# A change to a kernel

A Trainium2 kernel in raw Bass. Each change is traced through the code before it is run; then its result is given, and at the end why.

## The inputs

From the reference program:

~~~python
kernel_name = 'mk_dlrm_tower_d1_rec_r8_937e51'
~~~

The reference program's inputs, by name, type and shape:

~~~text
r_dense_features: float32 [512, 128]
ids: int32 [512, 26]
tbl_0: float32 [1250, 128]
tbl_1: float32 [1000, 128]
tbl_2: float32 [1250, 128]
tbl_3: float32 [125000, 128]
tbl_4: float32 [12500, 128]
tbl_5: float32 [1250, 128]
tbl_6: float32 [1000, 128]
tbl_7: float32 [1000, 128]
tbl_8: float32 [12500, 128]
tbl_9: float32 [12500, 128]
tbl_10: float32 [1000, 128]
tbl_11: float32 [1250, 128]
tbl_12: float32 [12500, 128]
tbl_13: float32 [1000, 128]
tbl_14: float32 [12500, 128]
tbl_15: float32 [1000, 128]
tbl_16: float32 [1000, 128]
tbl_17: float32 [1250, 128]
tbl_18: float32 [12500, 128]
tbl_19: float32 [12500, 128]
tbl_20: float32 [1250, 128]
tbl_21: float32 [1000, 128]
tbl_22: float32 [1000, 128]
tbl_23: float32 [12500, 128]
tbl_24: float32 [1000, 128]
tbl_25: float32 [1000, 128]
W_top1: float32 [607, 512]
b_top1: float32 [512]
W_top2: float32 [512, 256]
b_top2: float32 [256]
W_top3: float32 [256, 1]
~~~

## The kernel

This version passes the check below.

~~~python
from contextlib import ExitStack
from itertools import combinations
import numpy as np
import concourse.bass as bass
from concourse import mybir
ALU = mybir.AluOpType
ACT = mybir.ActivationFunctionType
F32 = mybir.dt.float32
F32R = mybir.dt.float32r
I32 = mybir.dt.int32
U32 = mybir.dt.uint32
P = 128
BATCH, DIM, TABLES = 512, 128, 26
TILES = BATCH // P
FEATURES = TABLES + 1
H1, H2 = 512, 256
ROWS = [1250, 1000, 1250, 125000, 12500, 1250, 1000, 1000, 12500, 12500, 1000, 1250, 12500,
        1000, 12500, 1000, 1000, 1250, 12500, 12500, 1250, 1000, 1000, 12500, 1000, 1000]
ONEHOT = [1, 6, 7, 10, 13, 15, 16, 21, 22, 24, 25]
GATHERED = [t for t in range(TABLES) if t not in ONEHOT]
NOH, NG = len(ONEHOT), len(GATHERED)
CHUNKS = 8
PADDED_ROWS = P * CHUNKS
PARTS = 2
SLOT_FEATURE = [1 + t for t in ONEHOT] + [1 + t for t in GATHERED] + [0]
DENSE_SLOT = FEATURES - 1
AGAIN = [DENSE_SLOT] + [DENSE_SLOT - 4 + g for g in range(4)]
SLOTS = FEATURES + len(AGAIN)
VECTORS = 12
SINGLES = FEATURES - 2 * VECTORS
SINGLES_AT = 9
QUADS = P // 4
UNITS = [(0, 8), (8, 8), (16, 8), (24, 8)]
BLOCKS = 3
CLASSES = VECTORS // BLOCKS
SCALAR_MOVES = (2, 3)
GROUP = 4
GROUPS = [list(range(g, min(g + GROUP, NG - GROUP) if g < NG - GROUP else NG)) for g in (NG - GROUP, *range(0, NG - GROUP, GROUP))]
RING = 4
GROUP_BEHIND = {1: 1, 3: 1, 5: 1, 7: 1, 8: 1, 9: 1}
EARLY_GROUPS = sum(GROUP_BEHIND.values())
WARM_UP = 7
HALVES = 2
SPREAD_REGION = {"vector": 0, "scalar": 1}
EARLY_REGION = 1
SCALAR_SPREADS = 2
SCALAR_CHUNKS = 1
FILL = 10
REST = 256
RESTING_TILES = 2
LATE_TILE = TILES - 1
FINE = (LATE_TILE,)
BIAS_BY_TENSOR = (LATE_TILE,)
PARTS_OF_H1 = [[(0, 1), (2, 3)]] * (TILES - 1) + [[(0, 1), (2,), (3,)]]
def halves_of(t):
    return 1 if t in FINE else 2
def cast_pieces(i):
    return HALVES if i == 0 else 1
def cast_number(i, piece):
    return sum(cast_pieces(k) for k in range(i)) + piece
def vector_of(slot):
    return SINGLES_AT + slot if slot < SINGLES else (slot - SINGLES) // 2
def plan_pairs():
    rows_of = [[f] + [FEATURES + n for n, g in enumerate(AGAIN) if g == f] for f in range(FEATURES)]
    pair_at = {}
    def place(pair, seen):
        for a, b in (pair, pair[::-1]):
            for r in rows_of[a]:
                cell = (r, vector_of(b))
                if cell in seen:
                    continue
                seen.add(cell)
                if cell not in pair_at or place(pair_at[cell][0], seen):
                    pair_at[cell] = (pair, b)
                    return True
        return False
    for pair in combinations(range(FEATURES), 2):
        assert place(pair, set())
    return pair_at
PAIR_AT = plan_pairs()
def plan_steps():
    groups = [("group", t, g) for t in range(TILES) for g in range(len(GROUPS))]
    def take(n):
        out = groups[:n]
        del groups[:n]
        return out
    steps = [("bcast", 0), ("bcast", 1), ("fill",), ("cast", 0, 0), ("mark", 0, 0), ("low", 0, 0), ("cast", 0, 1), ("mark", 0, 1), ("low", 0, 1)]
    steps += [("cast", 1, 0), ("mark", 1, 0), ("low", 1, 0), ("mark", 1, 1)]
    for i in range(NOH):
        n = i + 2
        if n < NOH:
            steps.append(("cast", n, 0))
        steps.append(("onehot", i))
        if i % 2 or i == NOH - 1:
            steps.append(("pair", i // 2))
        if i == NOH - 1:
            steps.append(("pair_rest", i // 2))
        if n < NOH:
            steps += [("bcast", n), ("mark", n, 0), ("low", n, 0), ("mark", n, 1)]
        if i == 0:
            steps.append(("dense",))
        steps += take(GROUP_BEHIND.get(i, 0))
    def gram(t, u):
        return [("gram", t, u)]
    def grams(t):
        return [("gram", t, u) for u in range(len(UNITS))]
    def moves(t, parts=range(4)):
        return [("moves", t, j) for j in parts]
    def layer1(t):
        return [step for part in range(len(PARTS_OF_H1[t])) for step in (("head", t, part), ("layer1", t, part))]
    def heads(t):
        return [("head", t, part) for part in range(len(PARTS_OF_H1[t]))]
    def products(t):
        return [("layer1", t, part) for part in range(len(PARTS_OF_H1[t]))]
    steps += gram(0, 0) + take(1) + gram(0, 1) + take(1) + gram(0, 2) + gram(0, 3) + [("sum",)] + moves(0)
    steps += grams(1) + moves(1) + layer1(0) + take(4) + [("layer2", 0)] + grams(2)
    steps += moves(2) + layer1(1) + take(1) + [("layer2", 1)] + take(1) + layer1(2) + [("layer2", 2)] + take(1)
    steps += [("bias", 3)] + heads(3) + take(1)
    steps += [("group_rest", *steps[-1][1:])] + grams(3) + moves(3)
    return steps + products(3) + [("layer2", 3), ("turn",)]
STEPS = plan_steps()
USES = [s for s in STEPS if s[0] in ("onehot", "group", "layer1", "layer2", "turn")]
USE = {s: n for n, s in enumerate(USES)}
LAST_PAIR = ("pair", (NOH - 1) // 2)
LAST_GROUP = ("group", LATE_TILE, len(GROUPS) - 1)
def evicted_by(s):
    if s[0] == "pair_rest":
        return ("vector",)
    if s[0] in ("dense", "pair", "group_rest", "turn"):
        return ("scalar",)
    if s[0] == "group":
        return ("vector",) if s[1] > 1 and s[2] in (0, 2) else ("scalar",)
    if s[0] == "layer1":
        return ("vector",) if s[2] == 1 else ("scalar",)
    return ("vector",) if s[0] == "layer2" else ()
EVICTIONS = {engine: [s for s in STEPS if engine in evicted_by(s)] for engine in ("scalar", "vector")}
def evictions_until(engine, s):
    return EVICTIONS[engine].index(s) + 1
def early_group(s):
    return s[0] == "group" and s[1] * len(GROUPS) + s[2] < EARLY_GROUPS
def late_group(s):
    return s[0] == "group" and s[1] == LATE_TILE and s[2] >= len(GROUPS) - 2
def first_touches():
    touched = [("layer1" if s[0] == "head" else "layer2", *s[1:]) if s[0] in ("head", "bias") else s for s in STEPS]
    return list(dict.fromkeys(s for s in touched if s in USE))
def plan_banks():
    bank_of, ring = {}, 0
    for s in first_touches():
        if early_group(s) or late_group(s):
            bank_of[s] = ("gram", (s[1] * len(GROUPS) + s[2]) % 2)
        else:
            bank_of[s] = ("ring", ring % RING)
            ring += 1
    emptied_by, holder = {}, {}
    for s in first_touches():
        if late_group(s):
            continue
        if bank_of[s] in holder:
            before = holder[bank_of[s]]
            if before[0] == "onehot":
                before = ("pair", before[1] // 2)
            if before in (LAST_PAIR, LAST_GROUP):
                before = (f"{before[0]}_rest", *before[1:])
            emptied_by[s] = before
        holder[bank_of[s]] = s
    return bank_of, emptied_by
BANK_OF, FREED_WITH = plan_banks()
def build(nc, dense_t, dense_qj_t, masks, ids_cols, ids_rows, tables, w_pairs, w_dense_a, w_dense_b, b1, w2, b2, w3, out):
    ctx = ExitStack()
    with ctx:
        def sb(name, shape, dt=F32):
            return ctx.enter_context(nc.sbuf_tensor(name, shape, dt))
        def sem(name):
            return ctx.enter_context(nc.semaphore(name))
        idx = sb("idx", [P, TILES * TABLES], I32)
        ids_in = sb("ids_in", [NOH, BATCH], I32)
        ids_r = sb("ids_r", [NOH, BATCH], F32R)
        pick = sb("pick", [NOH, NOH], F32R)
        row = sb("row", [P, CHUNKS])
        minus_row = sb("minus_row", [P, CHUNKS])
        ident = sb("ident", [P, P])
        warm = sb("warm", [P, 2])
        rest = sb("rest", [P, REST])
        gath = sb("gath", [P, LATE_TILE, NG, DIM])
        xT = sb("xT", [P, TILES, QUADS, 4, SLOTS])
        table = sb("table", [P, 3, CHUNKS * DIM])
        parts = sb("parts", [P, 2, PARTS, CHUNKS * DIM], F32R)
        distance = sb("distance", [P, 2, BATCH])
        ids_bc = sb("ids_bc", [P, 2, BATCH], I32)
        onehot = sb("onehot", [P, 2, CHUNKS, BATCH], F32R)
        overlaid = sb("overlaid", [P, VECTORS + SINGLES], I32)
        stage = sb("stage", [P, 2, 2, VECTORS, QUADS])
        pairs = sb("pairs", [P, 2, BLOCKS, P])
        wp = sb("wp", [P, BLOCKS, H1])
        wd = sb("wd", [P, 3, H1])
        denseT = sb("denseT", [P, BATCH])
        dense_qj = sb("dense_qj", [P, BATCH])
        b1_sb = sb("b1_sb", [P, H1 // P])
        w2_sb = sb("w2_sb", [P, H1 // P, H2])
        b2_bc = sb("b2_bc", [P, H2])
        ones = sb("ones", [1, P])
        w3_bc = sb("w3_bc", [P, H2])
        h1T = sb("h1T", [P, 2, H1 // P, P])
        h2 = sb("h2", [P, H2])
        h2w = sb("h2w", [P, H2])
        y = sb("y", [P, TILES])
        y_rows = sb("y_rows", [TILES, P])
        bank = [ctx.enter_context(nc.psum_tensor(f"bank{i}", [P, 2, 512], F32)) for i in range(RING // 2)]
        gram = [ctx.enter_context(nc.psum_tensor(f"gram{i}", [P, 2, 512], F32)) for i in range(len(UNITS) // 2)]
        idx_loaded = sem("idx_loaded")
        ids_loaded = sem("ids_loaded")
        ids_rounded = sem("ids_rounded")
        pick_ready = sem("pick_ready")
        bcast_full = {"scalar": sem("bcast_full_for_scalar"), "vector": sem("bcast_full_for_vector")}
        ids_bc_loaded = [sem(f"ids_bc_loaded{i}") for i in range(NOH)]
        table_loaded = [sem(f"table_loaded{i}") for i in range(NOH)]
        denseT_loaded = sem("denseT_loaded")
        dense_qj_loaded = sem("dense_qj_loaded")
        warm_zeroed = sem("warm_zeroed")
        wd_loaded = sem("wd_loaded")
        wp_loaded = sem("wp_loaded")
        b1_loaded = sem("b1_loaded")
        w2_loaded = sem("w2_loaded")
        b2_loaded = sem("b2_loaded")
        w3_loaded = sem("w3_loaded")
        rows_in = [[sem(f"rows_in{p}_{g}") for g in range(len(GROUPS))] for p in range(TILES)]
        rested = sem("rested")
        ident_zeroed = sem("ident_zeroed")
        ident_ready = sem("ident_ready")
        row_ready = sem("row_ready")
        minus_row_ready = sem("minus_row_ready")
        odd_overlaid = sem("odd_overlaid")
        wd_summed = sem("wd_summed")
        distance_ready = sem("distance_ready")
        onehots_ready = {"scalar": sem("onehots_by_scalar"), "vector": sem("onehots_by_vector")}
        high_ready = sem("high_ready")
        parts_ready = sem("parts_ready")
        bank_full = sem("bank_full")
        freed = {"scalar": sem("freed_by_scalar"), "vector": sem("freed_by_vector")}
        gram_full = sem("gram_full")
        base_copied = sem("base_copied")
        masks_loaded = sem("masks_loaded")
        staged = sem("staged")
        moved = {"scalar": sem("moved_by_scalar"), "vector": sem("moved_by_vector")}
        ones_ready = sem("ones_ready")
        biased = sem("biased")
        y_turned = sem("y_turned")
        y_stored = sem("y_stored")
        block = ctx.enter_context(nc.Block())
        def gathered(t, s):
            if t < LATE_TILE:
                return gath[:, t, s, :]
            return table[:, s // CHUNKS, s % CHUNKS * DIM:(s % CHUNKS + 1) * DIM]
        def bank_at(s):
            where, n = BANK_OF[s]
            if where == "ring":
                return bank[n // 2][:, n % 2, :]
            return gram[EARLY_REGION][:, n, :]
        @block.sync
        def _(sp):
            sp.dma_start(idx[:], ids_cols).then_inc(idx_loaded, 16)
            def load_table(i):
                if i >= 3:
                    sp.wait_ge(parts_ready, cast_number(i - 2, 0))
                sp.dma_start(table[:, i % 3, :], tables[ONEHOT[i]].rearrange("(p c) d -> p (c d)", c=CHUNKS)
                             ).then_inc(table_loaded[i], 16)
            def spread_ids(i):
                if i >= SCALAR_SPREADS + 2:
                    sp.wait_ge(onehots_ready["scalar"], HALVES * SCALAR_CHUNKS * (i - 1))
                sp.dma_start(ids_bc[:, i % 2, :], ids_rows[i:i + 1, :].broadcast_to([P, BATCH])
                             ).then_inc(ids_bc_loaded[i], 16)
            load_table(0)
            load_table(1)
            spread_ids(2)
            load_table(2)
            sp.dma_start(dense_qj[:], dense_qj_t).then_inc(dense_qj_loaded, 16)
            for i in range(3, NOH):
                load_table(i)
                spread_ids(i)
            sp.dma_start(denseT[:], dense_t).then_inc(denseT_loaded, 16)
            sp.dma_start(wd[:, 0, :], w_dense_a).then_inc(wd_loaded, 16)
            sp.dma_start(wd[:, 1, :], w_dense_b).then_inc(wd_loaded, 16)
            sp.dma_start(overlaid[:], masks).then_inc(masks_loaded, 16)
            sp.dma_start(wp[:], w_pairs).then_inc(wp_loaded, 16)
            sp.dma_start(b1_sb[:], b1).then_inc(b1_loaded, 16)
            sp.dma_start(w2_sb[:], w2).then_inc(w2_loaded, 16)
            sp.dma_start(b2_bc[:], b2.broadcast_to([P, H2])).then_inc(b2_loaded, 16)
            sp.dma_start(w3_bc[:], w3.broadcast_to([P, H2])).then_inc(w3_loaded, 16)
            sp.wait_ge(y_turned, 1)
            sp.dma_start(out.rearrange("(t p) o -> t (p o)", t=TILES), y_rows[:]).then_inc(y_stored, 16)
            sp.wait_ge(y_stored, 16)
        @block.gpsimd
        def _(pool):
            nc.gpsimd.memset(ident[:], 0.0).then_inc(ident_zeroed, 1)
            pool.wait_ge(ident_zeroed, 1)
            nc.gpsimd.affine_select(out=ident[:], in_=ident[:], compare_op=ALU.not_equal, fill=1.0, base=0,
                                    pattern=[[-1, P]], channel_multiplier=1).then_inc(ident_ready, 1)
            nc.gpsimd.iota(row[:], [[1, CHUNKS]], base=0, channel_multiplier=CHUNKS,
                           allow_small_or_imprecise_dtypes=True).then_inc(row_ready, 1)
            nc.gpsimd.iota(minus_row[:], [[-1, CHUNKS]], base=0, channel_multiplier=-CHUNKS,
                           allow_small_or_imprecise_dtypes=True).then_inc(minus_row_ready, 1)
            pool.wait_ge(idx_loaded, 16)
            for t in range(TILES):
                if t == LATE_TILE:
                    pool.wait_ge(parts_ready, cast_number(NOH, 0))
                for g, group in enumerate(GROUPS):
                    for s in group:
                        nc.gpsimd.indirect_dma_start(
                            gathered(t, s), None, tables[GATHERED[s]],
                            bass.IndirectOffsetOnAxis(
                                idx[:, t * TABLES + GATHERED[s]:t * TABLES + GATHERED[s] + 1].bitcast(U32), 0),
                        ).then_inc(rows_in[t][g], 16)
                    if t < RESTING_TILES:
                        nc.gpsimd.memset(rest[:], 0.0).then_inc(rested, 1)
                        pool.wait_ge(rested, len(GROUPS) * t + g + 1)
        def unit_columns(s, slots, vectors):
            _, t, u = s
            first_quad, quads = UNITS[u]
            n = halves_of(t)
            return (stage[:, t % 2, 0:n, vectors, first_quad:first_quad + quads],
                    gram[u // 2][:, u % 2, 0:quads * n * FEATURES].rearrange("p (q j c) -> p j c q", j=n, c=FEATURES
                                                                             )[:, :, slots, :])
        def overlay_mask(columns, halves, quads):
            n = columns.stop - columns.start
            return overlaid[:, columns].unsqueeze(1).unsqueeze(3).broadcast_to([P, halves, n, quads])
        def bcast_bank(i, engine):
            return gram[SPREAD_REGION[engine]][:, i % 2, :]
        def scalar_ids(i):
            return bcast_bank(i, "scalar") if i < SCALAR_SPREADS else ids_bc[:, i % 2, :]
        def half_chunks(half):
            n = CHUNKS // HALVES
            chunks = list(range(half * n, half * n + n))
            return chunks[:n - SCALAR_CHUNKS], chunks[n - SCALAR_CHUNKS:]
        def cast_columns(i, piece):
            n = CHUNKS * DIM // cast_pieces(i)
            return slice(piece * n, piece * n + n)
        def moves(s, classes):
            _, t, j = s
            for k in classes:
                yield (pairs[32 * k:32 * k + 32, t % 2, :, QUADS * j:QUADS * j + QUADS],
                       stage[32 * j:32 * j + 32, t % 2, j % halves_of(t), BLOCKS * k:BLOCKS * k + BLOCKS, :])
        def pair_slots(s, first_tile, tiles):
            first = 2 * s[1]
            both = min(2, NOH - first)
            n = slice(first_tile * P, (first_tile + tiles) * P)
            return (xT[:, first_tile:first_tile + tiles, :, :, first:first + both].rearrange("p t q j s -> p (t q j) s"),
                    bank[s[1] % (RING // 2)][:, 0:both, n].rearrange("p s n -> p n s"))
        def group_slots(s, first_quad, quads):
            _, t, g = s
            n = len(GROUPS[g])
            firsts = [NOH + GROUPS[g][0]]
            if firsts[0] in AGAIN:
                firsts.append(FEATURES + AGAIN.index(firsts[0]))
            for s0 in firsts:
                yield (xT[:, t, first_quad:first_quad + quads, :, s0:s0 + n].rearrange("p q j s -> p (q j) s"),
                       bank_at(s)[:, 0:n * P].rearrange("p (s n) -> p n s", s=n)[:, 4 * first_quad:4 * (first_quad + quads), :])
        def hidden(s):
            _, t, part = s
            for n, c in enumerate(PARTS_OF_H1[t][part]):
                yield h1T[:, t % 2, c, :], bank_at(s)[:, n * P:(n + 1) * P], b1_sb[:, c:c + 1]
        @block.scalar
        def _(act):
            act.dma_start(ids_in[:], ids_rows).then_inc(ids_loaded, 16)
            act.wait_ge(warm_zeroed, 1)
            nc.scalar.activation(warm[:, 1:2], warm[:, 0:1], ACT.Abs)
            act.wait_ge(minus_row_ready, 1)
            for s in STEPS:
                if s in USE and "scalar" in evicted_by(s):
                    act.wait_ge(bank_full, USE[s] + 1)
                if s[0] == "cast":
                    _, i, piece = s
                    act.wait_ge(table_loaded[i], 16)
                    if i >= 2:
                        act.wait_ge(bank_full, USE[("onehot", i - 2)] + 1)
                    c = cast_columns(i, piece)
                    nc.scalar.copy(parts[:, i % 2, 0, c], table[:, i % 3, c]).then_inc(high_ready, 1)
                elif s[0] == "mark":
                    _, i, half = s
                    if half == 0:
                        if i < SCALAR_SPREADS:
                            act.wait_ge(bcast_full["scalar"], i + 1)
                        else:
                            act.wait_ge(ids_bc_loaded[i], 16)
                    for k, c in enumerate(half_chunks(half)[1]):
                        n = (HALVES * i + half) * SCALAR_CHUNKS + k
                        if n >= 2:
                            act.wait_ge(onehots_ready["scalar"], n - 1)
                        nc.scalar.activation(distance[:, n % 2, :], scalar_ids(i), ACT.Abs,
                                             bias=minus_row[:, c:c + 1]).then_inc(distance_ready, 1)
                        act.wait_ge(distance_ready, n + 1)
                        nc.scalar.activation(onehot[:, i % 2, c, :], distance[:, n % 2, :], ACT.Relu, bias=1.0,
                                             scale=-1.0).then_inc(onehots_ready["scalar"], 1)
                elif s[0] == "gram":
                    n = len(UNITS) * s[1] + s[2]
                    act.wait_ge(gram_full, n + 1)
                    t, u = s[1:]
                    if t >= 2 and u == 0:
                        act.wait_ge(moved["vector"], t - 1)
                    dst, src = unit_columns(s, slice(SINGLES, FEATURES, 2), slice(0, VECTORS))
                    nc.scalar.copy(dst, src).then_inc(base_copied, 1)
                elif s[0] == "moves":
                    _, t, j = s
                    if j == 0:
                        if t >= 2:
                            act.wait_ge(bank_full, USE[("layer1", t - 2, 1)] + 1)
                        act.wait_ge(staged, len(UNITS) * (t + 1))
                    for dst, src in moves(s, SCALAR_MOVES):
                        last = nc.scalar.copy(dst, src)
                    if j == 3:
                        last.then_inc(moved["scalar"], 1)
                elif s[0] == "layer1" and "scalar" in evicted_by(s):
                    if s == ("layer1", 0, 0):
                        act.wait_ge(b1_loaded, 16)
                    if s[1] >= 2:
                        act.wait_ge(bank_full, USE[("layer2", s[1] - 2)] + 1)
                    for dst, src, bias in hidden(s):
                        last = nc.scalar.activation(dst, src, ACT.Relu, bias=bias)
                    last.then_inc(freed["scalar"], 1)
                elif s[0] == "turn":
                    nc.scalar.copy(y_rows[:], bank_at(s)[0:TILES, 0:P]).then_inc(y_turned, 1)
                elif s[0] == "dense":
                    act.wait_ge(dense_qj_loaded, 16)
                    nc.scalar.copy(xT[:, :, :, :, DENSE_SLOT:DENSE_SLOT + 2].rearrange("p t q j s -> p (t q j) s"),
                                   dense_qj[:].unsqueeze(2).broadcast_to([P, BATCH, 2])).then_inc(freed["scalar"], 1)
                elif s[0] == "pair":
                    act.wait_ge(bank_full, USE[("onehot", min(2 * s[1] + 1, NOH - 1))] + 1)
                    dst, src = pair_slots(s, 0, TILES // 2 if s == LAST_PAIR else TILES)
                    nc.scalar.copy(dst, src).then_inc(freed["scalar"], 1)
                elif s[0] == "group" and "scalar" in evicted_by(s):
                    for dst, src in group_slots(s, 0, QUADS // 2 if s == LAST_GROUP else QUADS):
                        last = nc.scalar.copy(dst, src)
                    last.then_inc(freed["scalar"], 1)
                elif s[0] == "group_rest":
                    for dst, src in group_slots(LAST_GROUP, QUADS // 2, QUADS // 2):
                        last = nc.scalar.copy(dst, src)
                    last.then_inc(freed["scalar"], 1)
        @block.vector
        def _(dve):
            nc.vector.memset(warm[:], 0.0).then_inc(warm_zeroed, 1)
            nc.vector.memset(ones[:], 1.0).then_inc(ones_ready, 1)
            dve.wait_ge(ident_ready, 1)
            nc.vector.tensor_copy(pick[:], ident[0:NOH, 0:NOH]).then_inc(pick_ready, 1)
            dve.wait_ge(ids_loaded, 16)
            nc.vector.tensor_copy(ids_r[:], ids_in[:]).then_inc(ids_rounded, 1)
            dve.wait_ge(row_ready, 1)
            for s in STEPS:
                if s in USE and "vector" in evicted_by(s):
                    dve.wait_ge(bank_full, USE[s] + 1)
                if s[0] == "low":
                    _, i, piece = s
                    dve.wait_ge(high_ready, cast_number(i, piece) + 1)
                    c = cast_columns(i, piece)
                    nc.vector.tensor_tensor(parts[:, i % 2, 1, c], table[:, i % 3, c],
                                            parts[:, i % 2, 0, c].bitcast(F32), ALU.subtract).then_inc(parts_ready, 1)
                elif s[0] == "mark":
                    _, i, half = s
                    if half == 0:
                        dve.wait_ge(bcast_full["vector"], i + 1)
                    chunks = half_chunks(half)[0]
                    c = slice(chunks[0], chunks[-1] + 1)
                    nc.vector.tensor_tensor(
                        onehot[:, i % 2, c, :],
                        bcast_bank(i, "vector").unsqueeze(1).broadcast_to([P, len(chunks), BATCH]),
                        row[:, c].unsqueeze(2).broadcast_to([P, len(chunks), BATCH]), ALU.is_equal
                    ).then_inc(onehots_ready["vector"], 1)
                elif s[0] == "gram":
                    n = len(UNITS) * s[1] + s[2]
                    if n == 0:
                        dve.wait_ge(masks_loaded, 16)
                    t, u = s[1:]
                    dve.wait_ge(base_copied, n + 1)
                    quads = UNITS[u][1]
                    dst, src = unit_columns(s, slice(SINGLES + 1, FEATURES, 2), slice(0, VECTORS))
                    nc.vector.copy_predicated(dst, overlay_mask(slice(0, VECTORS), halves_of(t), quads), src).then_inc(odd_overlaid, 1)
                    dve.wait_ge(odd_overlaid, n + 1)
                    dst, src = unit_columns(s, slice(0, SINGLES), slice(SINGLES_AT, SINGLES_AT + SINGLES))
                    nc.vector.copy_predicated(dst, overlay_mask(slice(VECTORS, VECTORS + SINGLES), halves_of(t), quads), src
                                              ).then_inc(staged, 1)
                elif s[0] == "moves":
                    _, t, j = s
                    if j == 0:
                        if t >= 2:
                            dve.wait_ge(bank_full, USE[("layer1", t - 2, 1)] + 1)
                        dve.wait_ge(staged, len(UNITS) * (t + 1))
                    for dst, src in moves(s, [k for k in range(CLASSES) if k not in SCALAR_MOVES]):
                        last = nc.vector.tensor_copy(dst, src)
                    if j == 3:
                        last.then_inc(moved["vector"], 1)
                elif s[0] == "layer1" and "vector" in evicted_by(s):
                    if s == ("layer1", 0, 1):
                        dve.wait_ge(b1_loaded, 16)
                    if s[1] >= 2:
                        dve.wait_ge(bank_full, USE[("layer2", s[1] - 2)] + 1)
                    for dst, src, bias in hidden(s):
                        last = nc.vector.tensor_scalar(dst, src, bias, 0.0, ALU.add, ALU.max)
                    last.then_inc(freed["vector"], 1)
                elif s[0] == "layer2":
                    t = s[1]
                    if t == 0:
                        dve.wait_ge(w3_loaded, 16)
                    else:
                        dve.wait_ge(freed["vector"], evictions_until("vector", ("layer2", t - 1)))
                    before_relu = bank_at(s)[:, 0:H2]
                    if t not in BIAS_BY_TENSOR:
                        if t == 0:
                            dve.wait_ge(b2_loaded, 16)
                        before_relu = h2[:]
                        nc.vector.tensor_tensor(h2[:], bank_at(s)[:, 0:H2], b2_bc[:], ALU.add).then_inc(biased, 1)
                        dve.wait_ge(biased, t + 1)
                    nc.vector.scalar_tensor_tensor(out=h2w[:], in0=before_relu, scalar=0.0, in1=w3_bc[:],
                                                   op0=ALU.max, op1=ALU.mult, accum_out=y[:, t:t + 1]
                                                   ).then_inc(freed["vector"], 1)
                elif s[0] == "pair_rest":
                    dve.wait_ge(freed["scalar"], evictions_until("scalar", LAST_PAIR))
                    dst, src = pair_slots(LAST_PAIR, TILES // 2, TILES // 2)
                    nc.vector.tensor_copy(dst, src).then_inc(freed["vector"], 1)
                elif s[0] == "group" and "vector" in evicted_by(s):
                    for dst, src in group_slots(s, 0, QUADS):
                        last = nc.vector.tensor_copy(dst, src)
                    last.then_inc(freed["vector"], 1)
                elif s[0] == "sum":
                    dve.wait_ge(wd_loaded, 32)
                    nc.vector.tensor_tensor(wd[:, 2, :], wd[:, 0, :], wd[:, 1, :], ALU.add).then_inc(wd_summed, 1)
        @block.tensor
        def _(pe):
            def wait_evicted(engine, s):
                pe.wait_ge(freed[engine], evictions_until(engine, s))
            def wait_slots(t, u):
                groups = [("group", t, g) for g in range(len(GROUPS))]
                for engine, evictions in EVICTIONS.items():
                    last = [s for s in evictions if s[0] in ("dense", "pair") or s in groups or
                            (s[0] == "pair_rest" and t >= TILES // 2) or
                            (s[0] == "group_rest" and t == LATE_TILE and UNITS[u][0] >= QUADS // 2)]
                    if last:
                        wait_evicted(engine, last[-1])
            pe.wait_ge(ident_ready, 1)
            for _ in range(WARM_UP):
                nc.tensor.transpose(bank[0][:, 0, 0:P], ident[:], ident[:])
            for s in STEPS:
                if s in USE:
                    dst = bank_at(s)
                    if s in FREED_WITH and s[0] != "layer1" and s != ("layer2", LATE_TILE):
                        for engine in evicted_by(FREED_WITH[s]):
                            wait_evicted(engine, FREED_WITH[s])
                if s[0] == "bcast":
                    i = s[1]
                    if i == 0:
                        pe.wait_ge(pick_ready, 1)
                        pe.wait_ge(ids_rounded, 1)
                    for engine in ("vector", "scalar") if i < SCALAR_SPREADS else ("vector",):
                        nc.tensor.matmul(bcast_bank(i, engine), pick[:, i:i + 1].broadcast_to([NOH, P]),
                                         ids_r[:], start=True, stop=True).then_inc(bcast_full[engine], 1)
                if s[0] == "fill":
                    for _ in range(FILL):
                        nc.tensor.transpose(bank[0][:, 0, 0:P], ident[:], ident[:])
                if s[0] == "onehot":
                    i = s[1]
                    for c in range(CHUNKS):
                        if c % (CHUNKS // HALVES) == 0:
                            half = HALVES * i + c // (CHUNKS // HALVES)
                            pe.wait_ge(onehots_ready["scalar"], SCALAR_CHUNKS * (half + 1))
                            pe.wait_ge(onehots_ready["vector"], half + 1)
                            piece = c // (CHUNKS // HALVES)
                            if piece < cast_pieces(i):
                                pe.wait_ge(parts_ready, cast_number(i, piece) + 1)
                        for part in range(PARTS):
                            last = nc.tensor.matmul(dst, parts[:, i % 2, part, c * DIM:(c + 1) * DIM],
                                                    onehot[:, i % 2, c, :],
                                                    start=(c == 0 and part == 0),
                                                    stop=(c == CHUNKS - 1 and part == PARTS - 1))
                    last.then_inc(bank_full, 1)
                elif s[0] == "group":
                    _, t, g = s
                    if late_group(s):
                        pe.wait_ge(staged, len(UNITS) * t)
                    pe.wait_ge(rows_in[t][g], 16 * len(GROUPS[g]))
                    for n, slot in enumerate(GROUPS[g]):
                        last = nc.tensor.transpose(dst[:, n * P:(n + 1) * P], gathered(t, slot), ident[:])
                    last.then_inc(bank_full, 1)
                elif s[0] == "gram":
                    _, t, u = s
                    n = len(UNITS) * t + u
                    wait_slots(t, u)
                    first_quad, quads = UNITS[u]
                    if t == 0 and u // 2 == EARLY_REGION:
                        wait_evicted("scalar", [s for s in EVICTIONS["scalar"] if early_group(s)][-1])
                    if t >= 1:
                        pe.wait_ge(staged, n - len(UNITS) + 1)
                    n = halves_of(t)
                    for q in range(quads):
                        for j in range(0, 4, n):
                            items = xT[:, t, first_quad + q, j:j + n, :]
                            last = nc.tensor.matmul(
                                gram[u // 2][32 * j:32 * (j + n), u % 2, q * n * FEATURES:(q + 1) * n * FEATURES],
                                items, items[:, :, 0:FEATURES], start=True, stop=True)
                    last.then_inc(gram_full, 1)
                elif s[0] == "bias":
                    pe.wait_ge(b2_loaded, 16)
                    pe.wait_ge(ones_ready, 1)
                    for engine in evicted_by(FREED_WITH[("layer2", s[1])]):
                        wait_evicted(engine, FREED_WITH[("layer2", s[1])])
                    nc.tensor.matmul(bank_at(("layer2", s[1]))[:, 0:H2], ones[:], b2_bc[0:1, :], start=True, stop=False)
                elif s[0] == "head":
                    _, t, part = s
                    if (t, part) == (0, 0):
                        pe.wait_ge(wd_summed, 1)
                        pe.wait_ge(denseT_loaded, 16)
                    dst = bank_at(("layer1", t, part))
                    for engine in evicted_by(FREED_WITH[("layer1", t, part)]):
                        wait_evicted(engine, FREED_WITH[("layer1", t, part)])
                    for n, c in enumerate(PARTS_OF_H1[t][part]):
                        nc.tensor.matmul(dst[:, n * P:(n + 1) * P], wd[:, 2, c * P:(c + 1) * P],
                                         denseT[:, t * P:(t + 1) * P], start=(n == 0), stop=False,
                                         skip_group_check=True)
                elif s[0] == "layer1":
                    _, t, part = s
                    if t == 0:
                        pe.wait_ge(wp_loaded, 16)
                    for engine in moved:
                        pe.wait_ge(moved[engine], t + 1)
                    for n, c in enumerate(PARTS_OF_H1[t][part]):
                        for r in range(BLOCKS):
                            last = nc.tensor.matmul(dst[:, n * P:(n + 1) * P], wp[:, r, c * P:(c + 1) * P],
                                                    pairs[:, t % 2, r, :], start=False,
                                                    stop=(r == BLOCKS - 1), skip_group_check=True)
                    last.then_inc(bank_full, 1)
                elif s[0] == "layer2":
                    t = s[1]
                    if t == 0:
                        pe.wait_ge(w2_loaded, 16)
                    for part, blocks in enumerate(PARTS_OF_H1[t]):
                        wait_evicted(evicted_by(("layer1", t, part))[0], ("layer1", t, part))
                        for c in blocks:
                            last = nc.tensor.matmul(dst[:, 0:H2], h1T[:, t % 2, c, :], w2_sb[:, c, :],
                                                    start=(c == 0 and t not in BIAS_BY_TENSOR),
                                                    stop=(c == H1 // P - 1))
                    last.then_inc(bank_full, 1)
                elif s[0] == "turn":
                    wait_evicted("vector", ("layer2", TILES - 1))
                    nc.tensor.matmul(dst[0:TILES, 0:P], y[:], ident[:], start=True, stop=True).then_inc(bank_full, 1)
def pair_rows():
    first = np.cumsum([0] + [FEATURES - 1 - f for f in range(FEATURES - 1)])
    rows = np.full((P, BLOCKS), -1)
    for (r, m), (pair, _) in PAIR_AT.items():
        lo, hi = sorted(SLOT_FEATURE[slot] for slot in pair)
        rows[32 * (m // BLOCKS) + r, m % BLOCKS] = DIM + first[lo] + hi - lo - 1
    assert sorted(rows[rows >= 0]) == list(range(DIM, DIM + FEATURES * (FEATURES - 1) // 2))
    return rows
def overlay_masks():
    slots = list(range(SINGLES + 1, FEATURES, 2)) + list(range(SINGLES))
    masks = np.zeros((SLOTS, len(slots)), np.int32)
    for (r, m), (_, column) in PAIR_AT.items():
        if column in slots:
            masks[r, slots.index(column)] = 1
    return np.tile(masks, (4, 1))
def kernel(**inputs):
    import concourse.bacc as bacc
    from concourse.bass_utils import run_bass_kernel_spmd
    w1 = np.asarray(inputs["W_top1"])
    ids = np.asarray(inputs["ids"])
    rows = pair_rows()
    w_pairs = np.zeros((P, BLOCKS, H1), w1.dtype)
    w_pairs[rows >= 0] = w1[rows[rows >= 0]]
    arrays = {
        "dense_t": np.asarray(inputs["r_dense_features"]).T,
        "dense_qj": np.asarray(inputs["r_dense_features"]).reshape(TILES, 4, QUADS, DIM).transpose(3, 0, 2, 1
                                                                                              ).reshape(DIM, BATCH),
        "masks": overlay_masks(),
        "ids_cols": ids.reshape(TILES, 4, QUADS, TABLES).transpose(2, 1, 0, 3).reshape(P, TILES * TABLES),
        "ids_rows": ids.T[ONEHOT].reshape(NOH, TILES, 4, QUADS).transpose(0, 1, 3, 2).reshape(NOH, BATCH),
        **{f"tbl_{t}": np.asarray(inputs[f"tbl_{t}"]) for t in GATHERED},
        **{f"tbl_{t}": np.pad(np.asarray(inputs[f"tbl_{t}"]), ((0, PADDED_ROWS - ROWS[t]), (0, 0))) for t in ONEHOT},
        "w_pairs": w_pairs,
        "w_dense_a": w1[:DIM],
        "w_dense_b": w1[-DIM:],
        "b1": np.asarray(inputs["b_top1"]).reshape(H1 // P, P).T,
        "w2": np.asarray(inputs["W_top2"]).reshape(H1 // P, P, H2).transpose(1, 0, 2),
        "b2": np.asarray(inputs["b_top2"]).reshape(1, H2),
        "w3": np.asarray(inputs["W_top3"]).reshape(1, H2),
    }
    arrays = {f"in_{k}": np.ascontiguousarray(v) for k, v in arrays.items()}
    nc = bacc.Bacc("TRN2", target_bir_lowering=False, num_devices=1)
    aps = {k[3:]: nc.dram_tensor(k, v.shape, mybir.dt.from_np(v.dtype), kind="ExternalInput").ap()
           for k, v in arrays.items()}
    out = nc.dram_tensor("out", (BATCH, 1), F32, kind="ExternalOutput").ap()
    build(nc, aps["dense_t"], aps["dense_qj"], aps["masks"], aps["ids_cols"], aps["ids_rows"], [aps[f"tbl_{t}"] for t in range(TABLES)],
          aps["w_pairs"], aps["w_dense_a"], aps["w_dense_b"], aps["b1"], aps["w2"], aps["b2"], aps["w3"], out)
    return run_bass_kernel_spmd(nc, [arrays], core_ids=[0]).results[0]["out"]
~~~

## The check

Each version is built for the chip and then run in the instruction-level simulator with its race detector on. The run must end, and the outputs must be finite and agree with the reference within bounds. A version can fail by a data race, a semaphore race, a deadlock, NaN or inf, wrong values, a read of memory that it has not written, or a refusal by the build. The simulator fills memory that was never written with NaN and refuses most reads of bytes that still belong to an earlier tile.

## Change 1, to the kernel above

~~~diff
--- before.py
+++ after.py
@@ -37,7 +37,7 @@
 GROUP = 4
 GROUPS = [list(range(g, min(g + GROUP, NG - GROUP) if g < NG - GROUP else NG)) for g in (NG - GROUP, *range(0, NG - GROUP, GROUP))]
 RING = 4
-GROUP_BEHIND = {1: 1, 3: 1, 5: 1, 7: 1, 8: 1, 9: 1}
+GROUP_BEHIND = {1: 1, 3: 1, 5: 1, 7: 1, 8: 1, 9: 1, NOH - 1: 2}
 EARLY_GROUPS = sum(GROUP_BEHIND.values())
 WARM_UP = 7
 HALVES = 2
@@ -49,15 +49,10 @@
 REST = 256
 RESTING_TILES = 2
 LATE_TILE = TILES - 1
-FINE = (LATE_TILE,)
 BIAS_BY_TENSOR = (LATE_TILE,)
 PARTS_OF_H1 = [[(0, 1), (2, 3)]] * (TILES - 1) + [[(0, 1), (2,), (3,)]]
-def halves_of(t):
-    return 1 if t in FINE else 2
-def cast_pieces(i):
-    return HALVES if i == 0 else 1
-def cast_number(i, piece):
-    return sum(cast_pieces(k) for k in range(i)) + piece
+def direct_chunks(i):
+    return CHUNKS // HALVES if i == 0 else 0
 def vector_of(slot):
     return SINGLES_AT + slot if slot < SINGLES else (slot - SINGLES) // 2
 def plan_pairs():
@@ -84,24 +79,22 @@
         out = groups[:n]
         del groups[:n]
         return out
-    steps = [("bcast", 0), ("bcast", 1), ("fill",), ("cast", 0, 0), ("mark", 0, 0), ("low", 0, 0), ("cast", 0, 1), ("mark", 0, 1), ("low", 0, 1)]
-    steps += [("cast", 1, 0), ("mark", 1, 0), ("low", 1, 0), ("mark", 1, 1)]
+    steps = [("bcast", 0), ("bcast", 1), ("fill",), ("mark", 0, 0), ("cast", 0), ("mark", 0, 1), ("low", 0)]
+    steps += [("cast", 1), ("mark", 1, 0), ("low", 1), ("mark", 1, 1)]
     for i in range(NOH):
         n = i + 2
         if n < NOH:
-            steps.append(("cast", n, 0))
+            steps.append(("cast", n))
         steps.append(("onehot", i))
         if i % 2 or i == NOH - 1:
             steps.append(("pair", i // 2))
         if i == NOH - 1:
             steps.append(("pair_rest", i // 2))
         if n < NOH:
-            steps += [("bcast", n), ("mark", n, 0), ("low", n, 0), ("mark", n, 1)]
+            steps += [("bcast", n), ("mark", n, 0), ("low", n), ("mark", n, 1)]
         if i == 0:
             steps.append(("dense",))
         steps += take(GROUP_BEHIND.get(i, 0))
-    def gram(t, u):
-        return [("gram", t, u)]
     def grams(t):
         return [("gram", t, u) for u in range(len(UNITS))]
     def moves(t, parts=range(4)):
@@ -112,11 +105,10 @@
         return [("head", t, part) for part in range(len(PARTS_OF_H1[t]))]
     def products(t):
         return [("layer1", t, part) for part in range(len(PARTS_OF_H1[t]))]
-    steps += gram(0, 0) + take(1) + gram(0, 1) + take(1) + gram(0, 2) + gram(0, 3) + [("sum",)] + moves(0)
-    steps += grams(1) + moves(1) + layer1(0) + take(4) + [("layer2", 0)] + grams(2)
-    steps += moves(2) + layer1(1) + take(1) + [("layer2", 1)] + take(1) + layer1(2) + [("layer2", 2)] + take(1)
-    steps += [("bias", 3)] + heads(3) + take(1)
-    steps += [("group_rest", *steps[-1][1:])] + grams(3) + moves(3)
+    steps += grams(0) + [("sum",)] + moves(0) + grams(1) + take(2) + layer1(0) + take(2) + moves(1)
+    steps += [("layer2", 0)] + grams(2) + moves(2) + layer1(1) + take(1) + [("layer2", 1)] + take(1) + layer1(2)
+    steps += take(1) + [("bias", 3)] + take(1)
+    steps += [("group_rest", *steps[-1][1:])] + grams(3) + moves(3) + [("layer2", 2)] + heads(3)
     return steps + products(3) + [("layer2", 3), ("turn",)]
 STEPS = plan_steps()
 USES = [s for s in STEPS if s[0] in ("onehot", "group", "layer1", "layer2", "turn")]
@@ -235,6 +227,7 @@
         onehots_ready = {"scalar": sem("onehots_by_scalar"), "vector": sem("onehots_by_vector")}
         high_ready = sem("high_ready")
         parts_ready = sem("parts_ready")
+        direct_done = sem("direct_done")
         bank_full = sem("bank_full")
         freed = {"scalar": sem("freed_by_scalar"), "vector": sem("freed_by_vector")}
         gram_full = sem("gram_full")
@@ -261,7 +254,9 @@
             sp.dma_start(idx[:], ids_cols).then_inc(idx_loaded, 16)
             def load_table(i):
                 if i >= 3:
-                    sp.wait_ge(parts_ready, cast_number(i - 2, 0))
+                    sp.wait_ge(parts_ready, i - 2)
+                    if direct_chunks(i - 3):
+                        sp.wait_ge(direct_done, 1)
                 sp.dma_start(table[:, i % 3, :], tables[ONEHOT[i]].rearrange("(p c) d -> p (c d)", c=CHUNKS)
                              ).then_inc(table_loaded[i], 16)
             def spread_ids(i):
@@ -302,7 +297,7 @@
             pool.wait_ge(idx_loaded, 16)
             for t in range(TILES):
                 if t == LATE_TILE:
-                    pool.wait_ge(parts_ready, cast_number(NOH, 0))
+                    pool.wait_ge(parts_ready, NOH)
                 for g, group in enumerate(GROUPS):
                     for s in group:
                         nc.gpsimd.indirect_dma_start(
@@ -316,13 +311,12 @@
         def unit_columns(s, slots, vectors):
             _, t, u = s
             first_quad, quads = UNITS[u]
-            n = halves_of(t)
-            return (stage[:, t % 2, 0:n, vectors, first_quad:first_quad + quads],
-                    gram[u // 2][:, u % 2, 0:quads * n * FEATURES].rearrange("p (q j c) -> p j c q", j=n, c=FEATURES
+            return (stage[:, t % 2, :, vectors, first_quad:first_quad + quads],
+                    gram[u // 2][:, u % 2, 0:quads * 2 * FEATURES].rearrange("p (q j c) -> p j c q", j=2, c=FEATURES
                                                                              )[:, :, slots, :])
-        def overlay_mask(columns, halves, quads):
+        def overlay_mask(columns, quads):
             n = columns.stop - columns.start
-            return overlaid[:, columns].unsqueeze(1).unsqueeze(3).broadcast_to([P, halves, n, quads])
+            return overlaid[:, columns].unsqueeze(1).unsqueeze(3).broadcast_to([P, 2, n, quads])
         def bcast_bank(i, engine):
             return gram[SPREAD_REGION[engine]][:, i % 2, :]
         def scalar_ids(i):
@@ -331,14 +325,13 @@
             n = CHUNKS // HALVES
             chunks = list(range(half * n, half * n + n))
             return chunks[:n - SCALAR_CHUNKS], chunks[n - SCALAR_CHUNKS:]
-        def cast_columns(i, piece):
-            n = CHUNKS * DIM // cast_pieces(i)
-            return slice(piece * n, piece * n + n)
+        def cast_columns(i):
+            return slice(direct_chunks(i) * DIM, CHUNKS * DIM)
         def moves(s, classes):
             _, t, j = s
             for k in classes:
                 yield (pairs[32 * k:32 * k + 32, t % 2, :, QUADS * j:QUADS * j + QUADS],
-                       stage[32 * j:32 * j + 32, t % 2, j % halves_of(t), BLOCKS * k:BLOCKS * k + BLOCKS, :])
+                       stage[32 * j:32 * j + 32, t % 2, j % 2, BLOCKS * k:BLOCKS * k + BLOCKS, :])
         def pair_slots(s, first_tile, tiles):
             first = 2 * s[1]
             both = min(2, NOH - first)
@@ -368,11 +361,11 @@
                 if s in USE and "scalar" in evicted_by(s):
                     act.wait_ge(bank_full, USE[s] + 1)
                 if s[0] == "cast":
-                    _, i, piece = s
+                    i = s[1]
                     act.wait_ge(table_loaded[i], 16)
                     if i >= 2:
                         act.wait_ge(bank_full, USE[("onehot", i - 2)] + 1)
-                    c = cast_columns(i, piece)
+                    c = cast_columns(i)
                     nc.scalar.copy(parts[:, i % 2, 0, c], table[:, i % 3, c]).then_inc(high_ready, 1)
                 elif s[0] == "mark":
                     _, i, half = s
@@ -447,9 +440,9 @@
                 if s in USE and "vector" in evicted_by(s):
                     dve.wait_ge(bank_full, USE[s] + 1)
                 if s[0] == "low":
-                    _, i, piece = s
-                    dve.wait_ge(high_ready, cast_number(i, piece) + 1)
-                    c = cast_columns(i, piece)
+                    i = s[1]
+                    dve.wait_ge(high_ready, i + 1)
+                    c = cast_columns(i)
                     nc.vector.tensor_tensor(parts[:, i % 2, 1, c], table[:, i % 3, c],
                                             parts[:, i % 2, 0, c].bitcast(F32), ALU.subtract).then_inc(parts_ready, 1)
                 elif s[0] == "mark":
@@ -471,10 +464,10 @@
                     dve.wait_ge(base_copied, n + 1)
                     quads = UNITS[u][1]
                     dst, src = unit_columns(s, slice(SINGLES + 1, FEATURES, 2), slice(0, VECTORS))
-                    nc.vector.copy_predicated(dst, overlay_mask(slice(0, VECTORS), halves_of(t), quads), src).then_inc(odd_overlaid, 1)
+                    nc.vector.copy_predicated(dst, overlay_mask(slice(0, VECTORS), quads), src).then_inc(odd_overlaid, 1)
                     dve.wait_ge(odd_overlaid, n + 1)
                     dst, src = unit_columns(s, slice(0, SINGLES), slice(SINGLES_AT, SINGLES_AT + SINGLES))
-                    nc.vector.copy_predicated(dst, overlay_mask(slice(VECTORS, VECTORS + SINGLES), halves_of(t), quads), src
+                    nc.vector.copy_predicated(dst, overlay_mask(slice(VECTORS, VECTORS + SINGLES), quads), src
                                               ).then_inc(staged, 1)
                 elif s[0] == "moves":
                     _, t, j = s
@@ -560,9 +553,16 @@
                             half = HALVES * i + c // (CHUNKS // HALVES)
                             pe.wait_ge(onehots_ready["scalar"], SCALAR_CHUNKS * (half + 1))
                             pe.wait_ge(onehots_ready["vector"], half + 1)
-                            piece = c // (CHUNKS // HALVES)
-                            if piece < cast_pieces(i):
-                                pe.wait_ge(parts_ready, cast_number(i, piece) + 1)
+                        if c < direct_chunks(i):
+                            if c == 0:
+                                pe.wait_ge(table_loaded[i], 16)
+                            last = nc.tensor.matmul(dst, table[:, i % 3, c * DIM:(c + 1) * DIM],
+                                                    onehot[:, i % 2, c, :].bitcast(F32), start=(c == 0), stop=False)
+                            if c == direct_chunks(i) - 1:
+                                last.then_inc(direct_done, 1)
+                            continue
+                        if c == direct_chunks(i):
+                            pe.wait_ge(parts_ready, i + 1)
                         for part in range(PARTS):
                             last = nc.tensor.matmul(dst, parts[:, i % 2, part, c * DIM:(c + 1) * DIM],
                                                     onehot[:, i % 2, c, :],
@@ -586,12 +586,12 @@
                         wait_evicted("scalar", [s for s in EVICTIONS["scalar"] if early_group(s)][-1])
                     if t >= 1:
                         pe.wait_ge(staged, n - len(UNITS) + 1)
-                    n = halves_of(t)
                     for q in range(quads):
-                        for j in range(0, 4, n):
-                            items = xT[:, t, first_quad + q, j:j + n, :]
+                        for half in range(2):
+                            items = xT[:, t, first_quad + q, 2 * half:2 * half + 2, :]
                             last = nc.tensor.matmul(
-                                gram[u // 2][32 * j:32 * (j + n), u % 2, q * n * FEATURES:(q + 1) * n * FEATURES],
+                                gram[u // 2][64 * half:64 * half + 64, u % 2,
+                                             q * 2 * FEATURES:(q + 1) * 2 * FEATURES],
                                 items, items[:, :, 0:FEATURES], start=True, stop=True)
                     last.then_inc(gram_full, 1)
                 elif s[0] == "bias":
~~~

### Trace

1. The hunks, in order.
 - `GROUP_BEHIND` gains `NOH - 1: 2`, so `EARLY_GROUPS` goes from 6 to 8. This touches the `gram[1]` banks.
 - `halves_of`, `cast_pieces` and `cast_number` go; `direct_chunks` comes (4 for i = 0, else 0).
 - `plan_steps` merges the two casts of table 0 and reorders the group, gram, moves and layer steps. `("layer2", 2)` moves behind `moves(3)`, and `heads(3)` moves behind it. This touches the ring banks.
 - The new semaphore is `direct_done`; `load_table` waits on it and on `parts_ready` at `i - 2`.
 - Pool waits for `parts_ready` at `NOH`.
 - `unit_columns`, `overlay_mask`, `moves` and the gram matmuls use two halves for every tile.
 - `cast` and `low` use `cast_columns(i)` and counts of `i + 1`.
 - The PE onehot step reads `table` directly in F32 for chunks 0 to 3 of table 0.

2. Group counts. NG = 15, so `GROUPS` starts at 11, 0, 4 and 8 with sizes 4, 4, 4 and 3, four groups per tile and 16 in all. The steps take 6 + 2 behind the onehots, then 2 + 2, then 1 + 1 + 1 + 1, which is 16. The final `take(1)` yields `("group", 3, 3)`, so `steps[-1][1:]` gives `group_rest` the values (3, 3), equal to `LAST_GROUP`. This closes.

3. Do the two extra early groups collide in `gram[1]`? Indices 6 and 7 are (1,2) and (1,3), at halves 0 and 1. `FREED_WITH` gives (1,0) and (1,1), both evicted by scalar, and PE waits for those. Gram (0,2) is guarded by `wait_evicted("scalar", ... early_group(s)][-1])`, which now names (1,3). ACT performs that eviction before its gram steps and needs nothing later from PE. This closes without a race or cycle.

4. Table 0, direct part. At c = 0, PE waits for `onehots_ready` scalar 1 and vector 1, then `table_loaded[0]` 16. It multiplies `table[:, 0, 0:128]` by the onehot seen as F32, N = 512 in one 2 KiB bank, with `start=True`. Chunks 1 to 3 accumulate with `start=False`. At c = 4 it waits for scalar 2, vector 2 and `parts_ready` 1, and `start=(c == 0 and part == 0)` is False. Cast 0 and low 0 write columns 512 to 1023 of `parts`, exactly what chunks 4 to 7 read. The chain is whole: 4 direct chunks, then 4 split ones, `stop` on the last. For i = 1, `c == direct_chunks(1)` is true at c = 0 and waits for `parts_ready` 2; for i = 10 it waits for 11. Both operands of a direct matmul are F32 in SBUF and the output is F32 PSUM. The Trainium skill does not speak of mixing F32 and F32R matmuls inside one group.

5. Can the `table` slot be overwritten too soon? `load_table(3)` reuses slot 0. It waits for `parts_ready` 1, which is low 0 (itself behind cast 0), and for `direct_done` 1, raised by chunk 3. `load_table(4)` waits for 2, low 1. Pool waits for 11. Cast 3 waited for `table_loaded[3]`, whose DMA was issued after `direct_done`, so the direct read is also ordered before the gathers. Is there a cycle at `direct_done`? PE reaches onehot 0 after two bcasts and the fill. Its marks need only `ids_loaded` and the iotas, and cast 2 needs only table 2, issued earlier by SP. This closes.

6. The `parts` and `onehot` slots. Cast i with i >= 2 waits for `bank_full` of onehot i-2 and precedes mark i on ACT. DVE's mark i waits for `bcast_full` i+1, and bcast i follows onehot i-2 on PE, where matmuls complete in program order. This closes.

7. Tile 3 with two halves. `items` is [128, 2, 32], so M = 64 and N = 54; 8 quads give 432 columns of 512. Row block j = 2·half + jj pairs with column index jj, and `stage[32 * j..., j % 2]` takes that diagonal block. The stage write covers both halves. The values are right and the bank holds them. Late groups (3,2) and (3,3) sit in `gram[1]`; `wait_slots(3, 2)` and `wait_slots(3, 3)` wait for vector through (3,2) and scalar through `group_rest`. This closes.

8. Ring banks, walked through `first_touches`. Onehots 0 to 10 take r0, r1, r2, r3, r0, r1, r2, r3, r0, r1, r2. Then group (2,0) takes r3 and (2,1) r0; layer1 (0,0) r1 and (0,1) r2; group (2,2) r3 and (2,3) r0; layer2 0 r1; layer1 (1,0) r2 and (1,1) r3; group (3,0) r0; layer2 1 r1; group (3,1) r2; layer1 (2,0) r3 and (2,1) r0. Group (3,2) is late, with no ring slot. `("bias", 3)` maps to `("layer2", 3)` and takes r1. Group (3,3) is late again. Then come layer2 2 on r2, and from `heads(3)` layer1 (3,0) on r3, (3,1) on r0 and (3,2) on r1.

9. Is r1 still held when layer1 (3,2) asks for it? `PARTS_OF_H1[3]` has three parts. Between the bias and the head of part 2 there are now three ring users (layer2 2 and parts 0 and 1), so part 2 is the fourth after the bias and `RING = 4` wraps onto the same bank. In the earlier order only the three heads followed the bias, and layer2 2 had been placed before it, so all four fitted. Now `holder[("ring", 1)]` is `("layer2", 3)`, hence `FREED_WITH[("layer1", 3, 2)] = ("layer2", 3)`.

10. What the head does. The PE branch for `head` runs `for engine in evicted_by(FREED_WITH[("layer1", t, part)]): wait_evicted(engine, ...)`. `evicted_by(("layer2", 3))` is vector, so PE waits for `freed["vector"]` at `evictions_until("vector", ("layer2", 3))`, the last entry of the vector list. DVE raises that only after `dve.wait_ge(bank_full, USE[("layer2", 3)] + 1)`. That `bank_full` comes from PE's layer2 3 step, which lies behind heads(3) and products(3) on PE's own queue. No other step raises the vector count that far: each entry of the list increments once. PE waits on DVE and DVE on PE.

11. Do the remaining waits fail earlier? Layer2 2 on r2 waits for group (3,1), evicted by scalar and issued earlier. Bias 3 on r1 waits for layer2 1, issued earlier. Layer1 (0,1) on r2 waits for `pair_rest`. Layer1 (3,0) waits for layer1 (2,0), and (3,1) for layer1 (2,1). ACT and DVE on tile 2 grams wait for `moved["vector"]` 1 and for `bank_full` of layer1 (0,1), both already behind. Nothing blocks before head (3,2).

12. Weighing. The direct F32 chunks and the new slot guard close by steps 4 and 5. The cycle at head (3,2) holds on every schedule, since it lies in the planned waits rather than in timing. The forecast is a deadlock; a builder objection to the mixed group is the only thing that could come first, and no line shows one.

Verdict before the run: it deadlocks (chance of passing: 2 in 100).

### Result

The version deadlocked.

~~~text
DeadlockException: Deadlock detected!
simulate(): machine quiescent with 9 timeline(s) still parked — deadlock:
  Core 0: PE waits for DVE, DVE waits for PE.
  Core 0: PE is stuck at I-1546 (Matmult, kernel.py:612): freed_by_vector (Sem168) is 11 and must be >= 13. DVE I-786 (TensorScalarPtr, kernel.py:488) would add 1, but comes 1 instruction after I-785, where DVE is stuck; 1 more instruction would add to it.
  Core 0: DVE is stuck at I-785 (EventSemaphore, just before kernel.py:488): bank_full (Sem166) is 36 and must be >= 38. PE I-1554 (Matmult, kernel.py:623) would add 1, but comes 7 instructions after I-1546, where PE is stuck; 4 more instructions would add to it.
  Core 0: SP is stuck at I-100 (DMACopy, kernel.py:285): y_turned (Sem177) is 0 and must be >= 1. ACT I-575 (TensorCopy, kernel.py:413) would add 1, but comes 5 instructions after I-568, where ACT is stuck.
  Core 0: ACT is stuck at I-568 (EventSemaphore, just before kernel.py:410): bank_full (Sem166) is 36 and must be >= 37. PE I-1554 (Matmult, kernel.py:623) would add 1, but comes 7 instructions after I-1546, where PE is stuck; 4 more instructions would add to it.
  Core 0: PL is stuck at I-1589 (EventSemaphore, just after kernel.py:303): barrier_Pool_Activation_PE_DVE_SP_gather (Sem96) is 0 and must be >= 4. ACT I-1580 (Drain, just after kernel.py:413) would add 1, but comes 7 instructions after I-568, where ACT is stuck; 3 more instructions would add to it.
~~~

## Trying a fix

Steps 9 and 10 found this fault. PE at kernel.py:612 is the head of layer1 (3,2), wanting `freed_by_vector` at 13, the eviction of layer2 3; the count is 11. DVE stops before line 488 with `bank_full` 36 of 38, and ACT wants 37. The repair must let `("layer2", 3)` take its ring bank after `("layer2", 2)`.

~~~diff
--- before.py
+++ after.py
@@ -108,6 +108,6 @@
     steps += grams(0) + [("sum",)] + moves(0) + grams(1) + take(2) + layer1(0) + take(2) + moves(1)
     steps += [("layer2", 0)] + grams(2) + moves(2) + layer1(1) + take(1) + [("layer2", 1)] + take(1) + layer1(2)
-    steps += take(1) + [("bias", 3)] + take(1)
-    steps += [("group_rest", *steps[-1][1:])] + grams(3) + moves(3) + [("layer2", 2)] + heads(3)
+    steps += take(2)
+    steps += [("group_rest", *steps[-1][1:])] + grams(3) + moves(3) + [("layer2", 2)] + heads(3) + [("bias", 3)]
     return steps + products(3) + [("layer2", 3), ("turn",)]
 STEPS = plan_steps()
~~~

Layer2 2 now takes r1, the three heads r2, r3 and r0, and the bias r1. The heads wait for group (3,1) and both parts of layer1 (2), the bias for layer2 2, and turn on r2 for layer1 (3,0); all are issued earlier on PE. `take(2)` still ends in (3,3), and `USES` keeps its order. The remaining risk is a fault in the mixed F32 and F32R group or the last steps that the deadlock hid; none shows in the code. Chance of passing: 90 in 100.

The patched version passed the check.

The run confirms that the cycle is gone and that the mixed F32 and F32R group agrees in the simulator; the patched version was not run on a chip. The patch cures the fault but gives up issuing the bias ahead of tile 3's grams. "The repair must let" is too strong: giving `PARTS_OF_H1[3]` two parts, as the other tiles have, would leave three ring uses between the bias and its closing matmul and also break the cycle, by the ring walk (not run). Placing `("layer2", 2)` ahead of the bias, as before the change, meets the stated condition and would let the bias stay ahead of tile 3's grams (not run).

## Why change 1 failed

`plan_banks` deals ring banks in first-touch order, and `first_touches` maps `("bias", 3)` to `("layer2", 3)`. The bias opens that use's bank long before its closing matmul, so with `RING = 4` at most three other ring uses may come between. A fourth gets the same bank and waits for the eviction of a use that PE has not yet finished.

In the original kernel `("layer2", 2)` preceded the bias, so the bias and three heads filled exactly four banks. By the code, the same semaphore cycle would hang a chip (not run).

The trace in hindsight. The forecast was right. Steps 8 to 10 decided it, and their ring walk recounts correctly. Step 5 is false in two phrases. "Its marks need only `ids_loaded` and the iotas" leaves out `bcast_full`, which needs `pick_ready`. "cast 2 needs only table 2" misses `act.wait_ge(bank_full, USE[("onehot", i - 2)] + 1)`, the wait for onehot 0. Step 11 is false in "ACT and DVE on tile 2 grams wait": only ACT's gram waits for `moved["vector"]`, and the `bank_full` wait stands in `moves`. None of these moves the finding. The doubt on mixing F32 and F32R in one group is settled for the build and simulator by the pass of the patched version, which keeps the direct chunks. The chip is not settled.

To carry over. When a change reorders steps whose banks are dealt in rotation by first touch, count the ring uses between a bank's early opening and its closing matmul. If a use wraps onto that bank and stands before the closing matmul on the same queue, the queue waits for an eviction that needs its own later matmul.
